# A change to a kernel

A Trainium2 kernel in raw Bass. Each change is traced through the code before it is run; then its result is given, and at the end why.

## The inputs

The reference program's inputs, by name, type and shape:

~~~text
x: float32 [8, 128, 512]
ctx_4096: float32 [8, 128, 512]
pos_BxS2: int32 [8, 128]
mask_BxSxS2_ik0: int32 [8, 128, 128]
g_xattn: float32 [1]
g_ffn: float32 [1]
L0_xattn_Wq: float32 [512, 4096]
L0_xattn_Wk: float32 [512, 1024]
L0_xattn_Wv: float32 [512, 1024]
L0_xattn_Wo: float32 [4096, 512]
L0_ffn_w12: float32 [1024, 512]
L0_ffn_b12: float32 [1024]
L0_ffn_w3: float32 [512, 512]
L0_ffn_b3: float32 [512]
~~~

## The kernel

This version passes the check below. Parts that the changes do not touch are left out, as marked.

~~~python
import concourse.bass as bass
import numpy as np
from concourse import mybir
from contextlib import ExitStack
F32 = mybir.dt.float32
F32R = mybir.dt.float32r
I32 = mybir.dt.int32
ALU = mybir.AluOpType
ACT = mybir.ActivationFunctionType
B, S, E = 8, 128, 512
H, KVH, D = 32, 8, 128
GH = H // KVH
KT = E // 128
TOK = B * S
HB = B // 2
HT = HB * S
MAX_POS, THETA = 512, 10000.0
EPS = 1e-5
SCORE_SCALE = -1.0 / float(np.sqrt(np.float32(D)))
MASKED = float(2.0 ** 100)
HUGE = float(3.0e38)
NEWTON = 3
NEWTON_OPS = 2 + 3 * NEWTON
UNITS = 2 * KVH
PAIRS = 2 * UNITS
KBLOCKS = UNITS
QBLOCKS = 4 * UNITS
# ... lines 28 to 35 stand in the diff
         ("K", 5, 0), ("V", 12), ("K", 5, 1), ("Q", 0), ("K", 6, 0), ("Q", 1), ("K", 6, 1), ("Q", 2), ("Q", 3),
         ("K", 7, 0), ("V", 13), ("K", 7, 1), ("V", 14), ("V", 15), ("Q", 4)]
K_ORDER = [blk[1:] for blk in STAGE if blk[0] == "K"]
ROT_ORDER = [blk for blk in STAGE if blk[0] != "V"]
TILES_AT = {-1: [("ctx", 0), ("ctx", 1), ("ctx", 2), ("ctx", 3)], 1: [("rope", 0), ("rope", 1)],
            2: [("ctx", 4), ("ctx", 5), ("ctx", 6), ("ctx", 7)], 5: [("rope", 2), ("rope", 3)],
            17: [("x", 0), ("x", 1)], 18: [("x", 2), ("x", 3)], 21: [("x", 4), ("x", 5)], 22: [("x", 6), ("x", 7)]}
TILES = [t for i in sorted(TILES_AT) for t in TILES_AT[i]]
H_T = len(TILES)
FFN_TILES = 12
LATE = 3
WARM = 8
WK_CHUNK = [0, 1, 6, 8, 12, 16, 18, 19]
WV_CHUNK = [[2, 3, 4, 5], [7, 9, 10, 11]]
WQ_CHUNK = [13, 14, 15, 17]
V_CHUNKS = sorted([0, 1, 2] + WV_CHUNK[1])
SPLITS_AT = {7: [6], 8: [7], 9: [8, 9], 10: [10], 11: [11], 13: [12], 14: [13], 15: [14], 16: [15],
             17: [16], 18: [17], 21: [18], 25: [19], 35: [20, 21, 22, 23]}
LOADS_AT = {0: [8], 1: [9], 2: [10], 3: [11], 4: [12], 5: [13], 7: [14], 8: [15], 9: [16], 10: [17], 11: [18],
            12: [19], 14: [20], 15: [21], 16: [22], 17: [23], 18: [24], 19: [25], 22: [26], 26: [27]}
Q_FIRST = [5, 6, 7]
def rope_table():
    inv_freq = (1.0 / THETA ** (np.arange(0, D, 2, dtype=np.float32) / np.float32(D))).astype(np.float32)
    angle = np.arange(MAX_POS, dtype=np.float32)[:, None] * inv_freq[None, :]
    c, s = np.cos(angle), np.sin(angle)
    return np.ascontiguousarray(np.concatenate([c, c, s, -s], axis=1).astype(np.float32))
def build(nc, x, ctx, pos, mask, g_x, g_f, Wq, Wk, Wv, Wo, w12, b12, w3, b3, out):
    table = nc.inline_tensor(rope_table(), "rope_table")
    table = table.ap() if hasattr(table, "ap") else table
    k_dram = nc.dram_tensor("k_scratch", [UNITS * 128, HB * 2 * S], F32, kind="Internal").ap()
    s_dram = nc.dram_tensor("s_scratch", [4 * 128, GH * S], F32, kind="Internal").ap()
    p_dram = nc.dram_tensor("p_scratch", [4 * 128, GH * S], F32, kind="Internal").ap()
    v_dram = nc.dram_tensor("v_scratch", [2 * KVH * 2 * 128, HB * D], F32, kind="Internal").ap()
    es = ExitStack()
    base = (nc.sbuf_base + 31) // 32 * 32
    at = {"top": base}
    def place(name, shape, dt, offset=None):
        size = int(np.prod(shape[1:])) * 4
        if offset is None:
            offset = at["top"]
            at["top"] += (size + 31) // 32 * 32
        at[name] = offset
        return nc.alloc_sbuf_tensor_at(name, shape, dt, offset=offset)
    def sem(name):
        return es.enter_context(nc.semaphore(name))
    with es:
        xT_hi, xT_lo = place("xT_hi", [128, KT, TOK], F32R), place("xT_lo", [128, KT, TOK], F32R)
        cT_hi, cT_lo = place("cT_hi", [128, KT, TOK], F32R), place("cT_lo", [128, KT, TOK], F32R)
        resid = place("resid", [128, B, E], F32)
# ... lines 85 to 91 left out
        k_parts = place("k_parts", [128, 2, HB, 2 * S], F32R)
        v_hi, v_lo = place("v_hi", [128, 2, HB, D], F32R), place("v_lo", [128, 2, HB, D], F32R)
# ... lines 94 to 122 left out
        ks_parts = place("ks_parts", [128, 2, HB, 2 * S], F32R, at["o_hi"])
# ... lines 124 to 182 left out
        pe_score, dve_masked, dve_mask = sems("pe_score", "dve_masked", "dve_mask")
# ... lines 184 to 200 left out
        def u(n):
            return n // 16, n // 2 % 8, n % 2
        def on_pe(n):
            return n < HEAD_T or n >= 4 * UNITS - TAIL_T
        def turned(n):
            return ST0 <= n < ST1
        def apart(t):
            return t.rearrange("p (b j a) -> p b a j", b=HB, j=4)
        def together(t):
            return t.rearrange("p (b a j) -> p b a j", b=HB, j=4)
        def masked_turn(n):
            return n + 1 if n < ST0 else n + 1 - (ST1 - ST0)
        def turn_of(n):
            return n + 1 if n < HEAD_T else HEAD_T + n - (4 * UNITS - TAIL_T) + 1
# ... lines 215 to 328 left out
        def _(sp):
# ... lines 330 to 407 left out
            def store_p(gg, c, k):
                n = n_of(gg, c, k)
                slot = 2 * (c % 2) + k
                sp.wait_ge(dve_pblk, n + 1 - HEAD_T)
                sp.dma_start(p_dram[slot * 128:(slot + 1) * 128, :], p_blk[:, k, :]).then_inc(p_stored[k], 16)
            def load_p(gg, c, k):
                n = n_of(gg, c, k)
                slot = 2 * (c % 2) + k
                sp.wait_ge(p_stored[k], 16 * swap_turn(gg, c))
                if not (isinstance(n, int) and n < HEAD_T + 2):
                    sp.wait_ge(act_pThi, n - 1)
                    sp.wait_ge(pool_pTlo, n - 1 - HEAD_T)
                sp.dma_start(p32[:, k, :].rearrange("p (i x) -> p i x", i=4),
                             p_dram[slot * 128:(slot + 1) * 128, :].rearrange("(i c) (j x) -> (c j) i x", i=4, j=4)).then_inc(p_loaded[k], 16)
# ... lines 422 to 427 left out
            def store_s(n):
                k, slot = n % 2, n % 4
                sp.wait_ge(dve_sblk, n + 1 - ST0)
                sp.dma_start(s_dram[slot * 128:(slot + 1) * 128, :], s_blk[:, k, :]).then_inc(s_stored[k], 16)
            def load_s(n):
                k, slot, m = n % 2, n % 4, (n - ST0) // 2
                sp.wait_ge(s_stored[k], 16 * (m + 1))
                if m:
                    sp.wait_ge(dve_mask, n - 1)
                sp.dma_start(s32[:, k, :].rearrange("p (j x) -> p j x", j=4),
                             s_dram[slot * 128:(slot + 1) * 128, :].rearrange("(j b) (i x) -> (b i) j x", j=4, i=4)).then_inc(s_loaded[k], 16)
# ... lines 439 to 683 left out
            load_next_chunk(40)
            store_p(*u(41))
            next_v(1, 5)
            store_s(43)
            load_p(*u(41))
            load_next_chunk(41)
            load_s(43)
            store_p(*u(42))
            store_s(44)
            load_p(*u(42))
            next_k(0, 6)
            load_s(44)
            store_p(*u(43))
            store_s(45)
            load_next_chunk(42)
            load_p(*u(43))
            load_next_chunk(43)
            load_s(45)
            store_p(*u(44))
            store_s(46)
            load_s(46)
            load_next_chunk(44)
            load_p(*u(44))
            store_p(*u(45))
            store_s(47)
            load_next_chunk(45)
            load_p(*u(45))
            next_v(0, 6)
            load_s(47)
            store_p(*u(46))
            store_s(48)
            next_k(1, 6)
            load_p(*u(46))
            load_s(48)
            store_p(*u(47))
            store_s(49)
            load_p(*u(47))
            load_next_chunk(46)
            load_s(49)
            load_next_chunk(47)
            store_p(*u(48))
            store_s(50)
            load_s(50)
            load_p(*u(48))
            load_next_chunk(48)
            store_p(*u(49))
            store_s(51)
            load_s(51)
            load_p(*u(49))
# ... lines 733 to 751 stand in the diff
            ffn_load(6)
            ffn_load(7)
            ffn_load(8)
            ffn_load(9)
            bias_load(0)
            next_v(1, KVH - 1)
            ffn_load(10)
            ffn_load(11)
            bias_load(1)
            store_out(0)
            store_out(1)
            store_out(2)
            store_out(3)
            store_out(4)
            store_out(5)
            store_out(6)
            store_out(7)
            sp.wait_ge(out_stored, 16 * B)
        @block.tensor
        def _(pe):
            def three(dst, st, mv_, start, stop):
                nc.tensor.matmul(dst, st[0], mv_[0], start=start, stop=False)
                nc.tensor.matmul(dst, st[0], mv_[1], start=False, stop=False)
                return nc.tensor.matmul(dst, st[1], mv_[0], start=False, stop=stop)
            def transpose4(dst, src):
                for t in range(4):
                    mm = nc.tensor.transpose(dst[:, t * 128:(t + 1) * 128], src(t), ident[:, :])
                return mm
            def tiles_done(t):
                pe.wait_ge(act_tile, t + 1)
                pe.wait_ge(dve_tile, lo_count(t))
            def tile(what, b):
                t = tile_of(what, b)
                if t >= 4:
                    tiles_done(t - 4)
                if what == "ctx":
                    pe.wait_ge(ctx_loaded[b], 16)
                    mm = transpose4(tile_bank(t), lambda k: ctx_raw[:, b, k * 128:(k + 1) * 128])
                elif what == "x":
                    pe.wait_ge(act_xn, b + 1)
                    mm = transpose4(tile_bank(t), lambda k: xnorm[:, b % 4, k * 128:(k + 1) * 128])
                else:
                    pe.wait_ge(rope_loaded[2 * b], 16)
                    pe.wait_ge(rope_loaded[2 * b + 1], 16)
                    mm = transpose4(tile_bank(t), lambda k: rope_tok[:, 2 * b + k % 2, (k // 2) * 128:(k // 2 + 1) * 128])
                mm.then_inc(pe_tile, 1)
            def k_block(r, kk, part=None):
                group, half = K_ORDER[kk]
                s = WK_CHUNK[group]
# ... lines 801 to 825 left out
            def q_block(gg, e, r=None):
                bank = (e if r is None else r) % 2
                r = KBLOCKS + 16 * gg + e if r is None else r
                if isinstance(gg, int) and 16 * gg + e < 8:
                    s = WQ_CHUNK[e % 4]
                else:
                    s = 16 * gg + 16 + 8 * (e // 8) + e % 4
                pe.wait_ge(act_whi, s + 1)
                pe.wait_ge(pool_wlo, pool_split(s))
                pe.wait_ge(dve_rot, r - 1)
                hi, lo = wq_parts(e % 4)
                half = (e // 4) % 2
                tk = slice(half * HT, (half + 1) * HT)
                for k in range(KT):
                    w = slice(k * 128, (k + 1) * 128)
                    mm = three(f_bank[bank][:, :], (hi[:, w], lo[:, w]), (xT_hi[:, k, tk], xT_lo[:, k, tk]), k == 0, k == KT - 1)
                mm.then_inc(pe_kq, 1)
            def warm(n):
                for _ in range(n):
                    nc.tensor.transpose(pv_bank[:, 0:128], ident[:, :], ident[:, :])
            pe.wait_ge(ident_done, 1)
            warm(WARM)
            tile("ctx", 0)
            warm(6)
            tile("ctx", 1)
            tile("ctx", 2)
            tile("ctx", 3)
            warm(3)
            tiles_done(tile_of("ctx", 1))
            k_block(0, 0, 0)
            tiles_done(tile_of("ctx", 3))
            kk = vi = r = 0
            for i, blk in enumerate(STAGE[:-1]):
                if blk[0] == "K":
                    if kk == 2:
                        tiles_done(tile_of("ctx", 7))
                    k_block(r, kk, 1 if kk == 0 else None)
                    kk += 1
                elif blk[0] == "V":
                    v_block(vi)
                    vi += 1
                else:
                    if blk[1] == 0:
                        tiles_done(tile_of("x", 7))
                    q_block(0, blk[1], r)
                r += blk[0] != "V"
                for what, b in TILES_AT.get(i, []):
                    tile(what, b)
            def scores(gg, c, k):
                n = n_of(gg, c, k)
                half, b = (c // 2) % 2, 2 * (c % 2) + k
                pe.wait_ge(act_qhi, n + 1)
                pe.wait_ge(pool_qlo, n + 1)
                if k == 0:
                    pe.wait_ge(k_loaded[half], 16 * (2 * gg + c // 4 + 1))
                if turned(n):
                    if n == ST0:
                        pe.wait_ge(dve_mask, ST0)
                    else:
                        pe.wait_ge(dve_sblk, n - ST0)
                    three(s_banks[:, 0:512], (k_parts[:, half, b, 0:S], k_parts[:, half, b, S:2 * S]),
                          (q_hi[:, k].rearrange("p h s -> p (h s)"), q_lo[:, k].rearrange("p h s -> p (h s)")), True, True).then_inc(pe_score, 1)
# ... lines 888 to 894 stand in the diff
                    nc.tensor.matmul(s_banks[:, 256 * h:256 * (h + 1)], q_hi[:, k, h, :], k_parts[:, half, b, :], start=True, stop=False)
                    mm = nc.tensor.matmul(s_banks[:, 256 * h:256 * h + 128], q_lo[:, k, h, :], k_parts[:, half, b, 0:128], start=False, stop=True)
                mm.then_inc(pe_score, 1)
            def prob_transpose(gg, c, k):
                n = n_of(gg, c, k)
                pe.wait_ge(pool_norm, n + 1)
                if n == 0:
                    pe.wait_ge(dve_vlo, 16)
                elif n > 4 * UNITS - TAIL_T or n < HEAD_T:
                    pe.wait_ge(act_pThi, n)
                    pe.wait_ge(dve_pTlo, turn_of(n) - 1)
                transpose4(t_bank, lambda h: prob[:, k, h, :]).then_inc(pe_pT, 1)
            def pv(gg, c, k):
                n = n_of(gg, c, k)
                half, b = (c // 2) % 2, 2 * (c % 2) + k
                pe.wait_ge(act_pThi, n + 1)
                if on_pe(n):
                    pe.wait_ge(dve_pTlo, turn_of(n))
                else:
                    pe.wait_ge(pool_pTlo, n + 1 - HEAD_T)
                if b == 0:
                    pe.wait_ge(v_loaded[half], 32 * (2 * gg + c // 4 + 1))
                if not (isinstance(n, int) and n == 0):
                    pe.wait_ge(act_ohi, n)
                    pe.wait_ge(dve_olo, n)
                three(pv_bank[:, :], (v_hi[:, half, b, :], v_lo[:, half, b, :]),
                      (pT_hi[:, k].rearrange("p h s -> p (h s)"), pT_lo[:, k].rearrange("p h s -> p (h s)")), True, True).then_inc(pe_pv, 1)
            def out_proj(gg, c, k):
                n = n_of(gg, c, k)
                s = 16 * gg + 16 + 8 * (c // 4) + GH + 3
                pe.wait_ge(act_ohi, n + 1)
                pe.wait_ge(dve_olo, n + 1)
                pe.wait_ge(act_whi, s + 1)
                pe.wait_ge(pool_wlo, pool_split(s))
                bank = bank_of_out(gg, c, k)
                if bank is not o_bank[k]:
                    pe.wait_ge(dve_rot, ROTS - 1 + k)
                elif isinstance(gg, int) and 8 * gg + c == PAIRS - 1:
                    pe.wait_ge(dve_acc, n - 1)
                else:
                    pe.wait_ge(dve_acc, n + 1)
                for h in range(GH):
                    mm = three(bank[:, :], (o_hi[:, k, h, :], o_lo[:, k, h, :]), wo_parts((c // 4) % 2, h), h == 0, h == GH - 1)
                mm.then_inc(pe_out, 1)
            def h_tile(b):
                pe.wait_ge(act_xn, B + b + 1)
                if b < 2:
                    pe.wait_ge(dve_mask, 8 * KVH)
                elif b < 4:
                    tiles_done(H_T + b - 2)
                elif b == 4:
                    pe.wait_ge(act_pThi, 8 * KVH)
                    pe.wait_ge(dve_pTlo, HEAD_T + TAIL_T)
# ... lines 948 to 989 left out
            prob_transpose(0, 0, 0)
# ... lines 991 to 994 left out
            prob_transpose(0, 0, 1)
# ... lines 996 to 1135 left out
            out_proj(*u(34))
            scores(*u(39))
            pv(*u(35))
            q_block(0, 44)
            out_proj(*u(35))
            pv(*u(36))
            scores(*u(40))
            q_block(0, 45)
            out_proj(*u(36))
            scores(*u(41))
            pv(*u(37))
            q_block(0, 46)
            scores(*u(42))
            out_proj(*u(37))
            pv(*u(38))
            q_block(0, 47)
            out_proj(*u(38))
            pv(*u(39))
            scores(*u(43))
            q_block(0, 48)
            out_proj(*u(39))
            scores(*u(44))
            pv(*u(40))
            q_block(0, 49)
            out_proj(*u(40))
            scores(*u(45))
            pv(*u(41))
            q_block(0, 50)
            out_proj(*u(41))
            scores(*u(46))
            pv(*u(42))
            q_block(0, 51)
            out_proj(*u(42))
            pv(*u(43))
            scores(*u(47))
            q_block(0, 52)
            out_proj(*u(43))
            scores(*u(48))
            pv(*u(44))
            q_block(0, 53)
            out_proj(*u(44))
            pv(*u(45))
            scores(*u(49))
            q_block(0, 54)
            q_block(0, 55)
            pv(*u(46))
            scores(*u(50))
            out_proj(*u(45))
            pv(*u(47))
# ... lines 1185 to 1218 stand in the diff
            q_block(0, 63)
            pv(3, 3, 1)
            prob_transpose(3, 4, 1)
            scores(3, 5, 1)
            out_proj(3, 3, 0)
            pv(3, 4, 0)
            out_proj(3, 3, 1)
            prob_transpose(3, 5, 0)
            scores(3, 6, 0)
            pv(3, 4, 1)
            out_proj(3, 4, 0)
            prob_transpose(3, 5, 1)
            scores(3, 6, 1)
            pv(3, 5, 0)
            out_proj(3, 4, 1)
            scores(3, 7, 0)
            prob_transpose(3, 6, 0)
            pv(3, 5, 1)
            out_proj(3, 5, 0)
            prob_transpose(3, 6, 1)
            scores(3, 7, 1)
            pv(3, 6, 0)
            out_proj(3, 5, 1)
            prob_transpose(3, 7, 0)
            pv(3, 6, 1)
            out_proj(3, 6, 0)
            pv(3, 7, 0)
            prob_transpose(3, 7, 1)
            out_proj(3, 6, 1)
            h_tile(0)
            pv(3, 7, 1)
            h_tile(1)
            out_proj(3, 7, 0)
            h_tile(2)
            h_tile(3)
            out_proj(3, 7, 1)
            up(0, 0)
            up(0, 1)
            h_tile(4)
            h_tile(5)
            up(0, 2)
            h_tile(6)
            h_tile(7)
            up(0, 3)
            up(1, 0)
            up(1, 1)
            up(1, 2)
            up(1, 3)
            down(0, 0)
# ... lines 1268 to 1275 left out
        def _(act):
# ... lines 1277 to 1335 left out
            def exps(gg, c, k):
                n = n_of(gg, c, k)
                act.wait_ge(dve_mask, n + 1)
# ... lines 1339 to 1399 left out
            def mask_columns(half):
                if half:
                    act.wait_ge(dve_mask, ST0)
                else:
                    act.wait_ge(dve_pTlo, HEAD_T)
                hi(mask_bank[half].rearrange("p (b j a) -> p b j a", b=HB, j=4),
                   mfill[:, HB * half:HB * half + HB, :].rearrange("p b (a j) -> p b j a", j=4), act_mask2)
# ... lines 1407 to 1788 left out
        def _(pool):
# ... lines 1790 to 1839 left out
            def pT_lo_split(gg, c, k):
                pool.wait_ge(act_pThi, n_of(gg, c, k) + 1)
                pool.wait_ge(pe_pv, n_of(gg, c, k) - 1)
                nc.gpsimd.tensor_tensor(heads_by_q_block(pT_lo[:, k]), by_q_block(p32[:, k]), heads_by_q_block(f32(pT_hi[:, k])),
                                        ALU.subtract).then_inc(pool_pTlo, 1)
# ... lines 1845 to 2089 left out
            pT_lo_split(*u(42))
            split_chunk(*pair_chunks(*u(43)[:2])[1])
            q_lo_split(*u(46))
            norm(*u(44))
            pT_lo_split(*u(43))
            q_lo_split(*u(47))
            split_chunk(*pair_chunks(*u(44)[:2])[0])
            add_q(0, 50)
            norm(*u(45))
            add_q(0, 51)
            split_chunk(*pair_chunks(*u(45)[:2])[1])
            q_lo_split(*u(48))
            pT_lo_split(*u(44))
            norm(*u(46))
            split_chunk(*pair_chunks(*u(46)[:2])[0])
            add_q(0, 52)
            pT_lo_split(*u(45))
            q_lo_split(*u(49))
            norm(*u(47))
            add_q(0, 53)
            pT_lo_split(*u(46))
            q_lo_split(*u(50))
            norm(*u(48))
            add_q(0, 54)
            split_chunk(*pair_chunks(*u(47)[:2])[1])
            pT_lo_split(*u(47))
            q_lo_split(*u(51))
            norm(*u(49))
            split_chunk(*pair_chunks(*u(48)[:2])[0])
            add_q(0, 55)
            split_chunk(*pair_chunks(*u(49)[:2])[1])
            pT_lo_split(*u(48))
            q_lo_split(*u(52))
            norm(*u(50))
            add_q(0, 56)
            pT_lo_split(*u(49))
            split_chunk(*pair_chunks(*u(50)[:2])[0])
            norm(*u(51))
            pT_lo_split(*u(50))
            add_q(0, 57)
            q_lo_split(*u(53))
            q_lo_split(3, 3, 0)
            norm(3, 2, 0)
            pT_lo_split(3, 1, 1)
            split_chunk(*pair_chunks(3, 1)[1])
            split_chunk(*pair_chunks(3, 2)[0])
            pT_lo_split(3, 2, 0)
            q_lo_split(3, 3, 1)
            add_q(0, 58)
            add_q(0, 59)
            norm(3, 2, 1)
            norm(3, 3, 0)
# ... lines 2142 to 2153 stand in the diff
            add_q(0, 63)
            norm(3, 5, 0)
            ffn_lo(0)
            q_lo_split(3, 6, 0)
            q_lo_split(3, 6, 1)
            q_lo_split(3, 7, 0)
            norm(3, 5, 1)
            q_lo_split(3, 7, 1)
            norm(3, 6, 0)
            ffn_lo(1)
            ffn_lo(2)
            ffn_lo(3)
            norm(3, 6, 1)
            norm(3, 7, 0)
            ffn_lo(4)
            ffn_lo(5)
            ffn_lo(6)
            norm(3, 7, 1)
            ffn_lo(7)
            ffn_lo(8)
            ffn_lo(9)
            ffn_lo(10)
            ffn_lo(11)
        @block.vector
        def _(dve):
            dve.sem_inc(dve_acc, 2)
            dve.wait_ge(pos_loaded, 16)
            nc.vector.tensor_scalar(posf, pos_raw[:, :], 0.0, float(MAX_POS), ALU.is_lt, ALU.mult).then_inc(dve_small, 1)
            dve.wait_ge(dve_small, 1)
            nc.vector.tensor_tensor(posf, posf, pos_raw[:, :], ALU.add).then_inc(dve_small, 1)
            dve.wait_ge(dve_small, 2)
            nc.vector.tensor_scalar(pos_fix[:, :], posf, 0.0, float(MAX_POS - 1), ALU.max, ALU.min).then_inc(dve_small, 1)
            def lo(dst, src, hi_part, s):
                nc.vector.tensor_tensor(dst, src, f32(hi_part), ALU.subtract).then_inc(s, 1)
            def stats_of(b, s_cnt):
                nc.vector.bn_stats(stats, resid[:, b, :]).then_inc(dve_st, 1)
                dve.wait_ge(dve_st, s_cnt + 1)
                nc.vector.bn_aggr(mv[:, b, :], stats).then_inc(dve_st, 1)
                dve.wait_ge(dve_st, s_cnt + 2)
            def newton_op(op, done):
                op.then_inc(dve_newton, 1)
                dve.wait_ge(dve_newton, done)
            def inv_std_begin(b0, b1, done):
                v, y = var[:, b0:b1], rstd[:, b0:b1]
                newton_op(nc.vector.tensor_scalar(v, mv[:, b0:b1, 1], EPS, None, ALU.add), done + 1)
                newton_op(nc.vector.tensor_scalar(y.bitcast(I32), v.bitcast(I32), -0.5, float(0x5F3759DF), ALU.mult, ALU.add), done + 2)
            def newton_step(b0, b1, done, step):
                v, y, t = var[:, b0:b1], rstd[:, b0:b1], newton[:, b0:b1]
                done += 2 + 3 * step
# ... lines 2203 to 2285 left out
            def prob_free(n):
                if HEAD_T <= n < HEAD_T + 2:
                    dve.wait_ge(pe_pT, n - 1)
                elif n - 2 >= 4 * UNITS - TAIL_T:
                    dve.wait_ge(pe_pT, turn_of(n - 2))
                elif n >= HEAD_T:
                    dve.wait_ge(dve_pblk, n - 1 - HEAD_T)
            def score_blocks(gg, c, k):
                n = n_of(gg, c, k)
                dve.wait_ge(pe_score, n + 1)
                if n >= ST0 + 2:
                    dve.wait_ge(s_stored[k], 16 * ((n - ST0) // 2))
                nc.vector.transpose(s_blk[:, k, :].rearrange("p (i h a) -> p i h a", i=4, h=GH),
                                    s_banks[:, 0:512].rearrange("p (h i b) -> p i h b", h=GH, i=4)).then_inc(dve_sblk, 1)
            def mask_turned(gg, c, k):
                n = n_of(gg, c, k)
                dve.wait_ge(s_loaded[k], 16 * ((n - ST0) // 2 + 1))
                prob_free(n)
                if n == ST0:
                    dve.wait_ge(act_mask2, 1)
                elif n == ST0 + HB:
                    dve.wait_ge(act_mask2, 2)
                scores = s32[:, k, :].rearrange("p (j h a) -> p h j a", j=4, h=GH)
                fill = mask_bank[n % B // HB].rearrange("p (b j a) -> p b j a", b=HB, j=4)[:, n % HB]
                for h in range(GH):
                    op = nc.vector.tensor_tensor_reduce(prob[:, k, h, :].rearrange("p (j a) -> p j a", j=4), fill, scores[:, h], 1.0, HUGE,
                                                        ALU.add, ALU.min, nmin[k][:, h:h + 1])
                op.then_inc(dve_mask, 1)
            def mask_first(gg, c, k):
                n = n_of(gg, c, k)
                dve.wait_ge(pe_score, n + 1)
                prob_free(n)
                b = (2 * c + k) % B
                if isinstance(n, int) and n == 0:
                    dve.wait_ge(dve_small, 4)
                nc.vector.tensor_tensor(prob[:, k], s_parts[:, :, 1, :], mfill[:, b, :].unsqueeze(1).to_broadcast([128, GH, S]),
                                        ALU.add).then_inc(dve_masked, 1)
            def mask_rest(gg, c, k):
                n = n_of(gg, c, k)
                dve.wait_ge(dve_masked, masked_turn(n))
                dve.sem_inc(dve_go, 1)
                for h in range(GH):
                    op = nc.vector.tensor_tensor_reduce(prob[:, k, h, :], s_parts[:, h, 0, :], prob[:, k, h, :], 1.0, HUGE,
                                                        ALU.add, ALU.min, nmin[k][:, h:h + 1])
                op.then_inc(dve_mask, 1)
            def mask_scores(gg, c, k):
                mask_first(gg, c, k)
                mask_rest(gg, c, k)
            def recip(gg, c, k):
                dve.wait_ge(act_exp, n_of(gg, c, k) + 1)
                nc.vector.reciprocal(rrow[k], psum_row[k]).then_inc(dve_recip, 1)
            def p_blocks(gg, c, k):
                n = n_of(gg, c, k)
                dve.wait_ge(pool_norm, n + 1)
                if isinstance(n, int) and n < HEAD_T + 2:
                    dve.wait_ge(pool_klo, UNITS)
                else:
                    dve.wait_ge(p_stored[k], 16 * swap_turn(gg, c) - 16)
                keys = prob[:, k].rearrange("p h (j a) -> p j h a" if turned(n) else "p h (a j) -> p j h a", j=4)
                nc.vector.transpose(p_blk[:, k, :].rearrange("p (j h b) -> p j h b", j=4, h=GH),
                                    keys).then_inc(dve_pblk, 1)
            def pT_lo_split(gg, c, k):
                dve.wait_ge(act_pThi, n_of(gg, c, k) + 1)
                lo(pT_lo[:, k], k4(t_bank[:, :]), pT_hi[:, k], dve_pTlo)
            def o_lo_split(gg, c, k):
                dve.wait_ge(act_ohi, n_of(gg, c, k) + 1)
                lo(o_lo[:, k], k4(pv_bank[:, :]), o_hi[:, k], dve_olo)
            def add_out(gg, c, k):
                b = (2 * c + k) % B
                dve.wait_ge(pe_out, n_of(gg, c, k) + 1)
                nc.vector.scalar_tensor_tensor(out=resid[:, b, :], in0=bank_of_out(gg, c, k)[:, :], scalar=tg_x, in1=resid[:, b, :],
                                               op0=ALU.mult, op1=ALU.add).then_inc(dve_acc, 1)
            def h_stats(b):
                dve.wait_ge(dve_acc, 2 + 8 * (KVH - 1) + b + 1)
                stats_of(b, 2 * B + 2 * b)
            def h_lo(b):
                dve.wait_ge(act_tile, H_T + b + 1)
                sl = slice(b * 128, (b + 1) * 128)
                lo(xT_lo[:, :, sl], k4(h_bank(b)[:, :]), xT_hi[:, :, sl], dve_tile)
# ... lines 2365 to 2370 stand in the diff
            def gate(i):
                dve.wait_ge(act_silu, i + 1)
                if i >= 2:
                    dve.wait_ge(act_ghi, i - 1)
                    dve.wait_ge(dve_glo, i - 1)
                nc.vector.scalar_tensor_tensor(out=t_sin[:, i % 2, :], in0=up_bank[2 * (i % 2) + 1], scalar=b12_col[:, 4 + i % 4:5 + i % 4],
                                               in1=t_cos[:, i % 2, :], op0=ALU.add, op1=ALU.mult).then_inc(dve_gate, 1)
            def gated_lo(i):
                a_hi, a_lo = (wo_hi, wo_lo) if i < 4 else (act1_hi, act1_lo)
                dve.wait_ge(act_ghi, i + 1)
                lo(a_lo[:, i % 4, :], t_sin[:, i % 2, :], a_hi[:, i % 4, :], dve_glo)
            def bias3(n):
                if n == 0:
                    dve.wait_ge(bias3_loaded, 16)
                dve.wait_ge(dve_acc, 8 * KVH + 2)
                nc.vector.scalar_tensor_tensor(out=resid[:, n, :], in0=b3_row[:, :], scalar=tg_f, in1=resid[:, n, :],
                                               op0=ALU.mult, op1=ALU.add).then_inc(dve_b3, 1)
            def result(n):
                dve.wait_ge(pe_down, n + 1)
                dve.wait_ge(dve_b3, n + 1)
                nc.vector.scalar_tensor_tensor(out=resid[:, n, :], in0=o_bank[n % 2][:, :], scalar=tg_f, in1=resid[:, n, :],
                                               op0=ALU.mult, op1=ALU.add).then_inc(dve_out, 1)
            dve.wait_ge(act_small, 1)
            mask_scores(0, 0, 0)
            recip(0, 0, 0)
            rot_cos(len(ROT_ORDER) - 1, (len(ROT_ORDER) - 1) % 2, 1, False, True)
            rot_sin((len(ROT_ORDER) - 1) % 2, 1, False)
            mask_scores(0, 0, 1)
            pT_lo_split(0, 0, 0)
            cos_q(0, 5)
            sin_q(5)
            recip(0, 0, 1)
            cos_q(0, 6)
            mask_scores(0, 1, 0)
            sin_q(6)
            cos_q(0, 7)
            sin_q(7)
            pT_lo_split(0, 0, 1)
            recip(0, 1, 0)
            cos_q(0, 8)
            sin_q(8)
            o_lo_split(0, 0, 0)
            mask_scores(0, 1, 1)
            p_blocks(0, 1, 0)
            score_blocks(0, 2, 0)
            cos_q(0, 9)
            sin_q(9)
            add_out(0, 0, 0)
# ... lines 2419 to 2741 left out
            mask_turned(*u(44))
            cos_q(0, 50)
            add_out(*u(40))
            recip(*u(44))
            sin_q(50)
            p_blocks(*u(44))
            add_out(*u(41))
            score_blocks(*u(46))
            o_lo_split(*u(42))
            mask_turned(*u(45))
            cos_q(0, 51)
            recip(*u(45))
            sin_q(51)
            p_blocks(*u(45))
            add_out(*u(42))
            score_blocks(*u(47))
            mask_turned(*u(46))
            o_lo_split(*u(43))
            recip(*u(46))
            cos_q(0, 52)
            sin_q(52)
            add_out(*u(43))
            p_blocks(*u(46))
            score_blocks(*u(48))
            o_lo_split(*u(44))
            mask_turned(*u(47))
            cos_q(0, 53)
            recip(*u(47))
            sin_q(53)
            p_blocks(*u(47))
            add_out(*u(44))
            score_blocks(*u(49))
            mask_turned(*u(48))
            o_lo_split(*u(45))
            cos_q(0, 54)
            recip(*u(48))
            sin_q(54)
            p_blocks(*u(48))
            score_blocks(*u(50))
            mask_turned(*u(49))
            o_lo_split(*u(46))
            cos_q(0, 55)
            recip(*u(49))
            add_out(*u(45))
            o_lo_split(*u(47))
            sin_q(55)
            p_blocks(*u(49))
            score_blocks(*u(51))
            mask_turned(*u(50))
# ... lines 2791 to 2796 stand in the diff
            mask_turned(*u(51))
            o_lo_split(*u(48))
            cos_q(0, 57)
            sin_q(57)
# ... lines 2801 to 2839 stand in the diff
            sin_q(61)
            sin_q(62)
            add_out(3, 2, 1)
            recip(3, 4, 1)
            mask_scores(3, 5, 0)
            o_lo_split(3, 3, 0)
            pT_lo_split(3, 4, 0)
            ffn_tile(4)
            ffn_tile(5)
            cos_q(0, 63)
            sin_q(63)
            o_lo_split(3, 3, 1)
            recip(3, 5, 0)
            mask_scores(3, 5, 1)
            pT_lo_split(3, 4, 1)
            ffn_tile(6)
            add_out(3, 3, 0)
            recip(3, 5, 1)
            o_lo_split(3, 4, 0)
            mask_scores(3, 6, 0)
            pT_lo_split(3, 5, 0)
            o_lo_split(3, 4, 1)
            add_out(3, 3, 1)
            add_out(3, 4, 0)
            recip(3, 6, 0)
            mask_scores(3, 6, 1)
            pT_lo_split(3, 5, 1)
            o_lo_split(3, 5, 0)
            h_stats(0)
            recip(3, 6, 1)
            add_out(3, 4, 1)
            mask_scores(3, 7, 0)
            pT_lo_split(3, 6, 0)
            o_lo_split(3, 5, 1)
            h_stats(1)
            add_out(3, 5, 0)
            recip(3, 7, 0)
            pT_lo_split(3, 6, 1)
            mask_scores(3, 7, 1)
            o_lo_split(3, 6, 0)
            h_stats(2)
            add_out(3, 5, 1)
            recip(3, 7, 1)
            h_stats(3)
            o_lo_split(3, 6, 1)
            pT_lo_split(3, 7, 0)
            inv_std_begin(0, 4, NEWTON_OPS)
            newton_step(0, 4, NEWTON_OPS, 0)
            newton_step(0, 4, NEWTON_OPS, 1)
# ... lines 2889 to 2899 left out
            ffn_tile(7)
            ffn_tile(8)
# ... lines 2902 to 2905 left out
            ffn_tile(9)
# ... lines 2907 to 2918 left out
            ffn_tile(10)
            gated_lo(0)
            h_lo(4)
            ffn_tile(11)
# ... lines 2923 to 2971 left out
~~~

## The check

Each version is built for the chip and then run in the instruction-level simulator with its race detector on. The run must end, and the outputs must be finite and agree with the reference within bounds. A version can fail by a data race, a semaphore race, a deadlock, NaN or inf, wrong values, a read of memory that it has not written, or a refusal by the build. The simulator fills memory that was never written with NaN and refuses most reads of bytes that still belong to an earlier tile.

## Change 1, to the kernel above

~~~diff
--- before.py
+++ after.py
@@ -28,8 +28,8 @@
 ROTS = KBLOCKS + QBLOCKS
 RAW = 8
 CHUNKS = 16 + 8 * KVH
-HEAD_T, TAIL_T = 2, 11
-ST0, ST1 = 4, 52
+HEAD_T, TAIL_T = 2, 8
+ST0, ST1 = 4, 56
 STAGE = [("K", 0, 0), ("K", 1, 0), ("V", 0), ("V", 1), ("V", 2), ("V", 3),
          ("K", 0, 1), ("V", 4), ("K", 1, 1), ("V", 5), ("K", 2, 0), ("V", 6), ("K", 2, 1), ("V", 7),
          ("K", 3, 0), ("V", 8), ("K", 3, 1), ("V", 9), ("K", 4, 0), ("V", 10), ("K", 4, 1), ("V", 11),
@@ -733,19 +733,33 @@
             ffn_load(0)
             load_next_chunk(49)
             store_p(*u(50))
+            store_s(52)
             load_p(*u(50))
+            load_s(52)
             load_next_chunk(50)
             ffn_load(1)
             store_p(*u(51))
+            store_s(53)
             next_v(1, 6)
             load_p(3, 1, 1)
+            load_s(53)
             store_p(3, 2, 0)
+            store_s(54)
             next_k(0, 7)
             load_p(3, 2, 0)
+            load_s(54)
+            store_p(*u(53))
+            store_s(55)
+            load_p(*u(53))
+            load_s(55)
             ffn_load(2)
             ffn_load(3)
             ffn_load(4)
             next_k(1, KVH - 1)
+            store_p(*u(54))
+            load_p(*u(54))
+            store_p(*u(55))
+            load_p(*u(55))
             bias3_load()
             next_v(0, KVH - 1)
             ffn_load(5)
@@ -888,7 +902,7 @@
                     return
                 if n == ST1:
                     pe.wait_ge(dve_sblk, ST1 - ST0)
-                    pe.wait_ge(dve_mask, ST1 - HB)
+                    pe.wait_ge(dve_mask, ST1)
                 elif n >= 1:
                     pe.wait_ge(dve_mask, n)
                 for h in range(GH):
@@ -1185,34 +1199,31 @@
             scores(*u(51))
             out_proj(*u(46))
             q_block(0, 56)
+            scores(*u(52))
             out_proj(*u(47))
             pv(*u(48))
             q_block(0, 57)
-            scores(*u(52))
             pv(*u(49))
+            scores(*u(53))
             out_proj(*u(48))
             out_proj(3, 0, 1)
             pv(3, 1, 0)
             q_block(0, 58)
+            scores(*u(54))
             q_block(0, 59)
             pv(3, 1, 1)
-            scores(3, 2, 1)
+            scores(*u(55))
             out_proj(3, 1, 0)
             out_proj(3, 1, 1)
             pv(3, 2, 0)
-            scores(3, 3, 0)
             q_block(0, 60)
-            scores(3, 3, 1)
-            prob_transpose(3, 2, 1)
             q_block(0, 61)
-            prob_transpose(3, 3, 0)
             pv(3, 2, 1)
+            out_proj(3, 2, 0)
+            q_block(0, 62)
             scores(3, 4, 0)
-            out_proj(3, 2, 0)
+            out_proj(3, 2, 1)
             scores(3, 4, 1)
-            prob_transpose(3, 3, 1)
-            q_block(0, 62)
-            out_proj(3, 2, 1)
             scores(3, 5, 0)
             prob_transpose(3, 4, 0)
             pv(3, 3, 0)
@@ -2142,12 +2153,15 @@
             q_lo_split(3, 4, 0)
             q_lo_split(3, 4, 1)
             norm(3, 3, 1)
+            pT_lo_split(3, 2, 1)
             split_chunk(*pair_chunks(3, 2)[1])
             split_chunk(*pair_chunks(3, 3)[0])
+            pT_lo_split(3, 3, 0)
             add_q(0, 60)
             norm(3, 4, 0)
             q_lo_split(3, 5, 0)
             add_q(0, 61)
+            pT_lo_split(3, 3, 1)
             add_q(0, 62)
             norm(3, 4, 1)
             q_lo_split(3, 5, 1)
@@ -2365,6 +2379,8 @@
             def ffn_tile(t):
                 src, loaded, count = ffn_raw(t)
                 dve.wait_ge(loaded, count)
+                if t == 0:
+                    dve.wait_ge(dve_mask, ST1)
                 if t == RAW:
                     dve.wait_ge(pe_kq, ROTS)
                 nc.vector.transpose(ffn_f32(t).rearrange("p k (j b) -> p k j b", j=4), src.rearrange("p (j k a) -> p k j a", j=4, k=4)).then_inc(dve_ftile, 1)
@@ -2791,6 +2807,7 @@
             cos_q(0, 56)
             recip(*u(50))
             sin_q(56)
+            score_blocks(*u(52))
             add_out(*u(46))
             p_blocks(*u(50))
             add_out(*u(47))
@@ -2801,39 +2818,42 @@
             recip(*u(51))
             o_lo_split(3, 0, 1)
             p_blocks(*u(51))
-            mask_scores(3, 2, 0)
+            score_blocks(*u(53))
+            mask_turned(3, 2, 0)
             add_out(*u(48))
             add_out(3, 0, 1)
             o_lo_split(3, 1, 0)
             recip(3, 2, 0)
             p_blocks(3, 2, 0)
             cos_q(0, 58)
-            mask_scores(3, 2, 1)
+            score_blocks(*u(54))
+            mask_turned(3, 2, 1)
             o_lo_split(3, 1, 1)
-            ffn_tile(0)
             cos_q(0, 59)
+            score_blocks(*u(55))
             add_out(3, 1, 0)
-            ffn_tile(1)
-            ffn_tile(2)
             recip(3, 2, 1)
             sin_q(58)
             sin_q(59)
-            mask_scores(3, 3, 0)
+            p_blocks(3, 2, 1)
+            mask_turned(3, 3, 0)
             add_out(3, 1, 1)
             o_lo_split(3, 2, 0)
-            ffn_tile(3)
             recip(3, 3, 0)
-            pT_lo_split(3, 2, 1)
-            mask_scores(3, 3, 1)
+            mask_turned(3, 3, 1)
+            ffn_tile(0)
+            ffn_tile(1)
+            p_blocks(3, 3, 0)
             cos_q(0, 60)
             sin_q(60)
+            ffn_tile(2)
+            ffn_tile(3)
             mask_scores(3, 4, 0)
             recip(3, 3, 1)
-            pT_lo_split(3, 3, 0)
+            p_blocks(3, 3, 1)
             o_lo_split(3, 2, 1)
             mask_scores(3, 4, 1)
             recip(3, 4, 0)
-            pT_lo_split(3, 3, 1)
             cos_q(0, 61)
             cos_q(0, 62)
             add_out(3, 2, 0)
~~~

### Trace

1. The diff, hunk by hunk.
- Constants: TAIL_T 11→8, ST0/ST1 4,52→4,56. With UNITS = 16 there are 64 units. `turned` is now 4..55 and `on_pe` is n<2 or n>=56. Units 52..55 are (3,2,0), (3,2,1), (3,3,0), (3,3,1), and (3,4,0) is 56.
- SP: store_s/load_s for 52..55 and store_p/load_p for 53..55 (s_blk, s32, p_blk, p32).
- PE scores: at n == ST1 the dve_mask wait goes from ST1-HB to ST1.
- PE order: scores 52..55 move earlier, prob_transpose 53..55 go, and scores 56 comes after pv 53, out_proj 52 and q_block 62.
- Pool: pT_lo_split 53, 54, 55 are added.
- ffn_tile(0) waits dve_mask 56.
- DVE: score_blocks 52..55 and p_blocks 53..55 are added, mask_scores becomes mask_turned for 52..55, pT_lo_split 53..55 go, and ffn tiles move later.

2. Do the counts follow the constants? `masked_turn(56)` = 56+1-52 = 5, after units 0..3 gave 4. `turn_of(56)` = 2+56-56+1 = 3, after transposes 0 and 1. The last pool_pTlo count before the tail is 55+1-2 = 54, over units 2..55, and Pool now makes a call for each printed addition. `HEAD_T + TAIL_T` = 10 fits 2+8 DVE splits. The counts agree.

3. Score scratch. load_s(52): m = 24, s_stored[0] >= 400, which is stores 4,6..52, and dve_mask >= 51, so mask 50 has left s32[:,0]. load_s(55): m = 25, s_stored[1] >= 416, dve_mask >= 54, so mask 53 is done. score_blocks(52) waits s_stored[0] >= 384, so store 50 has left s_blk[:,0]. All slots are ordered.

4. Mask banks. Unit n reads `mask_bank[n % B // HB]`: 48..51 use index 0, 52..55 use index 1. Could untransposed scores 56, which cover 1024 columns of s_banks, overwrite a fill still in use? `pe.wait_ge(dve_mask, ST1)` = 56 holds them until mask 55 is done. For index 0, the transpose of 56 needs pool_norm 57, which comes long after mask 51.

5. prob reuse. mask_turned(54) needs dve_pblk >= 51, and p_blocks(52) is count 51, earlier on DVE. mask_turned(55) needs 52, and p_blocks(53) precedes it. mask_scores(56) needs 53: p_blocks(54) precedes it. mask_scores(57) needs 54: p_blocks(55) precedes it. mask_scores(58) takes the pe_pT branch, >= 3.

6. SP order. load_s(54) needs mask 52. store_p(53) needs dve_pblk 52, from p_blocks(53), which is before mask_turned(54) on DVE. store_p(54) stands behind ffn_load 2..4 and next_k(1,7), whose bodies are left out. The weight splits printed on Pool up to pair_chunks(3,3)[0] precede pT_lo_split(54). No loop is visible from the SP side for unit 53: load_p(53) needs p_stored[1], act_pThi 52 and pool_pTlo 50.

7. PE from scores 53 on. The new order is pv 49, scores 53, out_proj 48, 49, pv 50, q58, scores 54, q59, pv 51, scores 55, out_proj 50, 51, pv 52, q60, q61, pv 53, out_proj 52, q62, scores 56. scores 55 needs pool_qlo 56, from q_lo_split(3,3,1), behind pT_lo_split(52) on Pool. That needs pe_pv 51 (pv 50) and load_p(52), all reachable before scores 55. The ACT order is left out.

8. Now pv 53. Its lines are `pe.wait_ge(act_pThi, n + 1)` and, since 53 is no longer on_pe, `pe.wait_ge(pool_pTlo, n + 1 - HEAD_T)` = 52. Count 52 is the Pool split of unit 53, the new `pT_lo_split(3, 2, 1)`. What stands before it on Pool? The order is norm(3,2,1), norm(3,3,0), q_lo_split(3,4,0), q_lo_split(3,4,1), `norm(3, 3, 1)`, then `pT_lo_split(3, 2, 1)`. So Pool must get past norm 55 first.

9. What does norm 55 need? Its body is left out. It normalises the probabilities of unit 55, and the row reciprocals it needs are `nc.vector.reciprocal(rrow[k], psum_row[k]).then_inc(dve_recip, 1)` from recip(3,3,1). Where is that on DVE? The order is mask_turned(3,3,1), ffn_tile(0), ffn_tile(1), p_blocks(3,3,0), cos_q/sin_q 60, ffn_tile(2), ffn_tile(3), `mask_scores(3, 4, 0)`, `recip(3, 3, 1)`. Recip 55 thus stands behind mask_scores 56.

10. mask_scores 56 begins with mask_first: `dve.wait_ge(pe_score, n + 1)` = 57. pe_score is incremented once per scores call, so 57 is scores(3,4,0). On PE that call comes after pv(3,2,1), out_proj(3,2,0) and q_block(0, 62). PE issues in order and its wait in pv 53 holds back everything behind it.

11. The loop is closed: pv 53 (PE) waits for pT_lo_split 53 (Pool), behind norm 55 (Pool), which needs recip 55 (DVE), behind mask_scores 56 (DVE), which waits for scores 56 (PE), behind pv 53. Could any edge be met by another increment? pool_pTlo is 51 after unit 52, and the next source on Pool is the unit 53 split. pe_score is 56 after scores 55. Neither can move. Before the change pv 53 waited on dve_pTlo, from a DVE split ahead of mask_scores 56, so Pool's place behind norm 55 did not matter.

12. Remaining places. pT_lo_split 54 and 55 lie after the stall. ffn_tile(0)'s wait for dve_mask 56 is met, since mask_turned 55 stands just before it on DVE; which bytes ffn_f32 overlaps is left out. DVE's pT_lo_split(56) rests on act_pThi 57; the ACT guard on pT_hi is left out. dve_go now gets 12 increments instead of 16, and no printed line waits for it.

13. Weighing. The buffers and counts printed hold. The cycle of step 11 is made of in-order queues and exact counts, so it holds on every schedule. The only unseen link is norm's wait on the reciprocal, which its data demands. No earlier race was found in the printed lines. The forecast is that PE, Pool and DVE stop for ever around unit 53.

Verdict before the run: it deadlocks (chance of passing: 4 in 100).

### Result

The version deadlocked.

~~~text
DeadlockException: Deadlock detected!
simulate(): machine quiescent with 6 timeline(s) still parked — deadlock:
  Core 0: PL waits for DVE, DVE waits for PE, PE waits for PL.
  Core 0: PL is stuck at I-7509 (TensorTensor, kernel.py:1850): dve_recip (Sem193) is 55 and must be >= 56. DVE I-9135 (Reciprocal, kernel.py:2350) would add 1, but comes 11 instructions after I-9126, where DVE is stuck; 8 more instructions would add to it.
  Core 0: DVE is stuck at I-9126 (EventSemaphore, just before kernel.py:2335): pe_score (Sem189) is 56 and must be >= 57. PE I-4453 (Matmult, kernel.py:910) would add 1, but comes 40 instructions after I-4405, where PE is stuck; 7 more instructions would add to it.
  Core 0: PE is stuck at I-4405 (EventSemaphore, just before kernel.py:787): pool_pTlo (Sem199) is 51 and must be >= 52. PL I-7512 (TensorTensor, kernel.py:1854) would add 1, but comes 2 instructions after I-7509, where PL is stuck; 2 more instructions would add to it.
  Core 0: ACT is stuck at I-6407 (EventSemaphore, just before kernel.py:1290): pe_pv (Sem200) is 53 and must be >= 54. PE I-4408 (Matmult, kernel.py:789) would add 1, but comes 3 instructions after I-4405, where PE is stuck; 10 more instructions would add to it.
  Core 0: SP is stuck at I-1098 (DMACopy, kernel.py:412): dve_pblk (Sem196) is 53 and must be >= 54. DVE I-9138 (StreamTranspose, kernel.py:2359) would add 1, but comes 13 instructions after I-9126, where DVE is stuck.
~~~

## Trying a fix

Steps 8 to 11 name this loop: Pool lacks dve_recip 56 (at 55), DVE lacks pe_score 57 (at 56), PE lacks pool_pTlo 52 (at 51). The split of unit 53 must precede `norm(3, 3, 1)`; moving only the reciprocal would lean on an unseen ACT order.

~~~diff
--- before.py
+++ after.py
@@ -2153,6 +2153,6 @@
             q_lo_split(3, 4, 0)
             q_lo_split(3, 4, 1)
+            pT_lo_split(3, 2, 1)
             norm(3, 3, 1)
-            pT_lo_split(3, 2, 1)
             split_chunk(*pair_chunks(3, 2)[1])
             split_chunk(*pair_chunks(3, 3)[0])
~~~

PE stands past `act_pThi` 54 and `pe_pv` is 53, so the moved split finds its waits met and brings pool_pTlo to 52. pv 53, scores 56, mask 56 and reciprocal 55 can follow. The splits of 54 and 55 wait on norms whose scores precede pv 54 and pv 55 on PE. What remains is a fault that the stall hid: the left-out ACT order or the bytes of ffn_f32. A pass is more likely than not. Chance of passing: 77 in 100.

The patched version passed the check.

The run confirms that the swap of two Pool lines ends the deadlock; the patched version was not run on a chip. The patch cures the fault and keeps all of change 1, but `norm(3, 3, 1)` now starts behind that split's waits. "must precede" is too strong: `recip(3, 3, 1)` ahead of `mask_scores(3, 4, 0)` would cut another edge, untested. The forecast's doubts about left-out lines raised no fault in the check.

## Why change 1 failed

The deciding rule shows in the messages: each block issues in order, so a stalled wait holds back everything behind it. The Trainium skill's page "PSUM — Partial Sum Buffer" also calls the VectorE and GpSimd queues strict FIFO.

In the passing kernel the DVE split of unit 53 stood ahead of `mask_scores(3, 3, 1)`, which protected the order. A chip would hang too: none of the awaited increments could come.

The trace in hindsight. Steps 8 to 11 decided it and hold, edges and thresholds alike.

The result settles two things. Step 9 inferred norm's wait on the reciprocal from its data, as the body is left out; the message confirms it. Step 6 left open whether the stores of units 54 and 55 hang behind the ffn loads; SP had passed those loads and waited for the block transpose of unit 55, as a victim of the same cycle.

Step 4's remark on the first mask bank and step 12's doubts on the ffn bytes and the ACT guard rested on left-out lines. The deadlock did not settle them; the patched version ran past these places and the check reported no fault there.

To carry over. When an instruction that a wait counts on moves from one engine to another, walk the new engine's queue up to and including that instruction and check that nothing there depends, directly or through other engines, on work which the consumer's engine issues after its wait.
